# A change to a kernel

A Trainium2 kernel in Tile. Each change is traced through the code before it is run; then its result is given, and at the end why.

## The inputs

The reference program's inputs, by name, type and shape:

~~~text
r_seq: int32 [1024, 50]
r_lengths: int32 [1024]
L0_rec_emb_table: float32 [100001, 128]
L0_rec_gamma: float32 [128]
L0_rec_beta: float32 [128]
~~~

## The kernel

This version passes the check below.

~~~python
from contextlib import ExitStack
import numpy as np
import concourse.bacc as bacc
import concourse.bass as bass
import concourse.tile as tile
from concourse import mybir
from concourse._compat import with_exitstack
from concourse.bass_utils import run_bass_kernel_spmd
from concourse.masks import make_identity
F32 = mybir.dt.float32
BF16 = mybir.dt.bfloat16
F32R = mybir.dt.float32r
I32 = mybir.dt.int32
U32 = mybir.dt.uint32
U8 = mybir.dt.uint8
AF = mybir.ActivationFunctionType
ALU = mybir.AluOpType
P = 128
BN_EPS = 1e-5
V_TH = 1.0
HALF = 1024
KQ = HALF // P
BANK = 512
GROUP = 6
AHEAD = 6
ONLY = 5
TWICE = 2
ASIDE = 2
SHIFT = TWICE + ASIDE
FURTHER = {5: 1, 6: 2}
BY_SYNC = (12, 22, 31, 40, 49)
AT_ONCE = 32
EARLY = 2
SPARED = 120
PICKED = range(42, 97, 3)
TURN = 17
WIDTHS = 4 * [2] + 4 * [3] + 13 * [6]
NARROW, MIDDLE = 4, 8
@with_exitstack
def rec_kernel(
    ctx: ExitStack,
    tc: tile.TileContext,
    seq: bass.AP,
    lengths: bass.AP,
    table: bass.AP,
    gamma: bass.AP,
    beta: bass.AP,
    out: bass.AP,
):
    nc = tc.nc
    B, T = seq.shape
    N, D = table.shape
    NB = B // P
    outs = out.rearrange("(p n) c -> n p c", n=NB)
    assert D == P and B == HALF and T <= P // 2
    ctx.enter_context(tc.manual_schedule())
    const = ctx.enter_context(tc.tile_pool(name="const", bufs=1))
    embp = ctx.enter_context(tc.tile_pool(name="embT", bufs=1))
    rowp = ctx.enter_context(tc.tile_pool(name="rows", bufs=1))
    beside = ExitStack()
    asidep = beside.enter_context(tc.tile_pool(name="aside", bufs=1))
    countA = const.tile([P, P], F32R, tag="countA", name="countA")
    held_rows = const.tile([P, BANK], F32, tag="countB", name="held_rows")
    ids = const.tile([P, B - BANK - P], F32, tag="countC", name="ids")
    ident = const.tile([P, P], F32, tag="ident", name="ident")
    picks = const.tile([P, len(PICKED)], I32, tag="picks", name="picks")
    ends = const.tile([P - SPARED, len(PICKED[::2])], I32, tag="ends", name="ends")
    turned_by = const.tile([TURN, 2], F32, tag="turned_by", name="turned_by")
    parts = -(-N // HALF)
    assert sum(WIDTHS) == parts
    held = AHEAD * GROUP + SHIFT
    rows = {}
    split = {}
    free = []
    def pair(i):
        free.append([embp.tile([P, HALF], F32R, tag=f"{x}{i}", name=f"{x}_{i}") for x in ("hi", "lo")])
    def size(q):
        return min(HALF, N - q * HALF)
    def deep(q):
        return -(-size(q) // KQ)
    def group(g):
        at = g if g < AHEAD else AHEAD - 2 + g % 2
        r = rowp.tile([P, GROUP, HALF], F32, tag=f"rows{at}", name=f"rows_{g}")
        for k in range(GROUP):
            rows[g * GROUP + SHIFT + k if g else k + ASIDE * (k >= TWICE)] = r[:, k, :]
        return r
    runs = table[: N // KQ * KQ, :].rearrange("(n k) d -> n (k d)", k=KQ)
    def turn_by(m):
        nc.gpsimd.indirect_dma_start(
            out=turned_by[:m, :],
            out_offset=None,
            in_=table.rearrange("n (k d) -> (n k) d", d=2),
            in_offset=bass.IndirectOffsetOnAxis(ap=picks[:m, 0:1].bitcast(U32), axis=0),
        )
    def rows_of(r, which, j):
        nc.gpsimd.indirect_dma_start(
            out=r,
            out_offset=None,
            in_=runs,
            in_offset=bass.IndirectOffsetOnAxis(ap=which[: r.shape[0], j : j + 1].bitcast(U32), axis=0),
        )
    def pick(r, q, engine):
        j = PICKED.index(q)
        rows_of(r[:SPARED, :], picks, j)
        if j % 2:
            engine.dma_start(out=r[SPARED:, :], in_=runs[q * P + SPARED : (q + 1) * P, :])
            turn_by(TURN)
        else:
            turn_by(4)
            rows_of(r[SPARED:, :], ends, j // 2)
            turn_by(5)
    def fetch(r, k, q, n):
        engine = nc.sync if q < held else nc.scalar
        n = min(n, parts - q)
        whole = n - (size(q + n - 1) < HALF)
        wide = whole - (whole == n and q + whole - 1 in PICKED)
        if wide:
            engine.dma_start(
                out=r[:, k : k + wide, :],
                in_=table[q * HALF : (q + wide) * HALF, :].rearrange("(q p k) d -> p q (k d)", p=P, k=KQ),
            )
        if wide < whole:
            pick(r[:, k + wide, :], q + wide, engine)
        if whole < n:
            full, rest = divmod(size(parts - 1), KQ)
            c1 = (parts - 1) * HALF
            r = r[:, k + whole, :]
            if rest:
                at = full - full % 32
                nc.vector.memset(r[at : at + 32, :], 0.0)
                engine.dma_start(
                    out=r[full : full + 1, : rest * D],
                    in_=table[c1 + full * KQ : N, :].rearrange("(o k) d -> o (k d)", o=1),
                )
            if full:
                engine.dma_start(
                    out=r[:full, :],
                    in_=table[c1 : c1 + full * KQ, :].rearrange("(p k) d -> p (k d)", k=KQ),
                )
    def turned(q, pt):
        r = rows.pop(q)
        if q == 0:
            nc.vector.memset(r[0:1, :D], 0.0)
        pw = deep(q)
        for k0 in range(0, HALF, P):
            nc.tensor.transpose(pt[:, k0 : k0 + pw], r[:pw, k0 : k0 + D], ident[:pw, :pw])
    def views(q, pt, hi, lo):
        pw = deep(q)
        return (
            pt.rearrange("d (k p) -> d p k", k=KQ)[:, :pw, :],
            hi[:, : pw * KQ].rearrange("d (p k) -> d p k", k=KQ),
            lo[:, : pw * KQ].rearrange("d (p k) -> d p k", k=KQ),
        )
    def prepare(q, pt):
        turned(q, pt)
        split[q] = hi, lo = free.pop(0)
        vp, vh, vl = views(q, pt, hi, lo)
        nc.scalar.copy(vh, vp)
        nc.vector.tensor_tensor(vl, vp, vh.bitcast(F32), ALU.subtract)
    def product(po, q, n, k0, kw):
        kw += kw % 2
        for j, part in enumerate(split[q]):
            nc.tensor.matmul(
                po[:, :kw],
                lhsT=counts[n],
                rhs=part[:, k0 : k0 + kw],
                start=j == 0,
                stop=j == 1,
            )
    def store(n, c0, o):
        nc.sync.dma_start(out=outs[n, :, c0 : c0 + o.shape[1]], in_=o)
    with ExitStack() as ph:
        once = ph.enter_context(tc.tile_pool(name="once", bufs=1))
        lp = ph.enter_context(tc.tile_pool(name="lif", bufs=1))
        sp = ph.enter_context(tc.tile_pool(name="stats", bufs=3))
        up = ph.enter_context(tc.tile_pool(name="uF", bufs=1))
        gp = ph.enter_context(tc.tile_pool(name="gather", bufs=2))
        accp = ph.enter_context(tc.tile_pool(name="acc", bufs=1, space=bass.MemoryType.PSUM))
        vp = ph.enter_context(tc.tile_pool(name="v", bufs=1, space=bass.MemoryType.PSUM))
        idx = once.tile([P, NB, T], I32, tag="idx", name="idx")
        nc.sync.dma_start(out=idx, in_=seq.rearrange("(p n) t -> p n t", n=NB))
        len_i = once.tile([P, NB], I32, tag="len_i", name="len_i")
        nc.sync.dma_start(out=len_i, in_=lengths.rearrange("(p n) -> p n", n=NB))
        r0 = once.tile([P, D], F32, tag="r0", name="r0")
        nc.sync.dma_start(out=r0, in_=table[0:1, :].to_broadcast([P, D]))
        gb = once.tile([P, 2], F32, tag="gb", name="gb")
        nc.sync.dma_start(out=gb[:, 0:1], in_=gamma.rearrange("(d o) -> d o", o=1))
        nc.sync.dma_start(out=gb[:, 1:2], in_=beta.rearrange("(d o) -> d o", o=1))
        first = group(0)
        fetch(first, 0, 0, TWICE)
        spare = asidep.tile([P, ASIDE, HALF], F32, tag="aside", name="spare")
        for k in range(ASIDE):
            rows[TWICE + k] = spare[:, k, :]
        fetch(spare, 0, TWICE, ASIDE)
        fetch(first, TWICE, SHIFT, GROUP - TWICE)
        for g in range(1, EARLY):
            fetch(group(g), 0, g * GROUP + SHIFT, GROUP)
        es = {}
        def gather(t):
            es[t] = gp.tile([P, B], F32, tag="e", name=f"e_{t}")
            for n in range(NB - (t in BY_SYNC)):
                nc.gpsimd.indirect_dma_start(
                    out=es[t][:, n * P : (n + 1) * P],
                    out_offset=None,
                    in_=table,
                    in_offset=bass.IndirectOffsetOnAxis(ap=idx[:, n, t : t + 1].bitcast(U32), axis=0),
                )
        byte_rows = table.rearrange("n d -> (n d)").bitcast(U8)
        row_bytes = 4 * D
        starts = ids[:T, :P].bitcast(I32)
        regs = [nc.sync.alloc_register(f"row{k}") for k in range(AT_ONCE)]
        singles = {}
        def fetch_singles(i):
            t = BY_SYNC[i]
            rows_of = held_rows[:, i % (BANK // P) * P :][:, :P]
            singles[t] = rows_of
            for p0 in range(0, P, AT_ONCE):
                nc.sync.load(regs, starts[t : t + 1, p0 : p0 + AT_ONCE])
                for k, reg in enumerate(regs):
                    at = nc.sync.snap(reg, donate=True, min_val=0, max_val=(N - 1) * row_bytes)
                    nc.sync.dma_start(
                        out=rows_of[p0 + k : p0 + k + 1, :].bitcast(U8),
                        in_=byte_rows[bass.ds(at, row_bytes)].rearrange("(o b) -> o b", o=1),
                    )
        make_identity(nc, ident)
        isz = up.tile([P, NB, P], F32, tag="uF", name="isz")
        rb = up.tile([P, NB, P], F32, tag="uF", name="rb")
        gather(0)
        last_ids = ids[:, P : P + T]
        nc.vector.tensor_copy(last_ids, idx[:, NB - 1, :])
        ips = vp.tile([P, B], F32, tag="v0", name="ips")
        nc.tensor.transpose(ips[:T, :P], last_ids, ident)
        nc.vector.tensor_scalar_mul(starts, ips[:T, :P], float(row_bytes))
        fetch_singles(0)
        nc.vector.memset(isz, 0.0)
        for u in (0, P // 2):
            nc.vector.tensor_single_scalar(isz[:, :, u : u + T], idx, 0.0, ALU.is_equal)
        zps = vp.tile([P, B], F32, tag="v1", name="zps")
        for n in range(NB):
            nc.tensor.transpose(zps[:, n * P : (n + 1) * P], isz[:, n, :], ident)
        zT = once.tile([P, B], F32R, tag="zT", name="zT")
        nc.scalar.copy(zT, zps)
        r0hi = once.tile([P, D], F32R, tag="r0hi", name="r0hi")
        nc.scalar.copy(r0hi, r0)
        r0n = once.tile([P, D], F32, tag="r0n", name="r0n")
        nc.vector.tensor_scalar_mul(r0n, r0hi.bitcast(F32), -1.0)
        up2 = slice(P // 2, P)
        nc.vector.tensor_tensor(r0n[up2, :], r0hi[up2, :].bitcast(F32), r0[up2, :], ALU.subtract)
        sel = once.tile([P, P // 2], F32, tag="sel", name="sel")
        nc.vector.tensor_tensor(sel, ident[:, : P // 2], ident[:, P // 2 :], ALU.add)
        rl = once.tile([P, NB], F32, tag="rl", name="rl")
        nc.vector.tensor_copy(rl, len_i)
        nc.vector.reciprocal(rl, rl)
        nc.vector.tensor_copy(rb, rl.unsqueeze(2).to_broadcast([P, NB, P]))
        rps = vp.tile([P, B], F32, tag="v0", name="rps")
        for n in range(NB):
            nc.tensor.transpose(rps[:, n * P : (n + 1) * P], rb[:, n, :], ident)
        rlen = once.tile([P, B], F32, tag="rlen", name="rlen")
        nc.vector.tensor_copy(rlen, rps)
        hgb = once.tile([P, 3], F32, tag="hgb", name="hgb")
        nc.vector.tensor_scalar_mul(hgb[:, 0:1], gb[:, 0:1], 0.25)
        nc.vector.tensor_scalar_mul(hgb[:, 2:3], gb[:, 0:1], 0.5)
        nc.vector.tensor_scalar_mul(hgb[:, 1:2], gb[:, 1:2], 0.5)
        beta2 = gb[:, 1:2]
        eps = once.tile([P, 1], F32, tag="eps", name="eps")
        nc.vector.memset(eps, BN_EPS)
        less = once.tile([P, 1], F32, tag="less", name="less")
        nc.vector.memset(less, -V_TH)
        count = once.tile([P, B], BF16, tag="count", name="count")
        nc.vector.memset(count, 0.0)
        negv = once.tile([P, B], F32, tag="negv", name="negv")
        nc.vector.memset(negv, 0.0)
        pre = [accp.tile([P, BANK], F32, tag=f"pre{h}", name=f"pre{h}") for h in range(B // BANK)]
        ls = once.tile([P, ONLY, D], F32R, tag="ls", name="ls")
        def only(t):
            k = t % ONLY
            if k == 0:
                n = min(ONLY, T - t)
                nc.vector.tensor_tensor(
                    ls[:, :n, :],
                    r0n.unsqueeze(1).to_broadcast([P, n, D]),
                    sel[:, t : t + n].unsqueeze(2).to_broadcast([P, n, D]),
                    ALU.mult,
                )
            return ls[:, k, :]
        def correct(t, l):
            for h in range(B // BANK):
                nc.tensor.matmul(
                    pre[h],
                    lhsT=l,
                    rhs=zT[:, h * BANK : (h + 1) * BANK],
                    start=t == 0,
                    stop=False,
                    skip_group_check=True,
                )
        def over(t, v):
            d = lp.tile([P, B], BF16, tag="d", name=f"d_{t}")
            nc.scalar.activation(d, v, AF.Identity, bias=less)
            return d
        def rest(d, v, cs):
            nc.vector.scalar_tensor_tensor(negv[:, cs], d[:, cs], 0.0, v[:, cs], ALU.is_ge, ALU.subtract)
        def spiked(out, cs, v):
            nc.vector.scalar_tensor_tensor(out, v, V_TH, count[:, cs], ALU.is_ge, ALU.add)
        whole = slice(0, B)
        halves = [slice(h * BANK, (h + 1) * BANK) for h in range(B // BANK)]
        pieceA, pieceB, pieceC = slice(0, P), slice(P, P + BANK), slice(P + BANK, B)
        warm = accp.tile([P, HALF], F32, tag="po0", name="warm")
        def keep_busy(tile, times):
            for k in range(times):
                nc.tensor.transpose(warm[:, k % KQ * P : (k % KQ + 1) * P], tile, ident)
        v = None
        correct(0, only(0))
        l = only(1)
        gather(1)
        for t in range(T):
            last = t == T - 1
            e = es.pop(t)
            uF = up.tile([P, B], F32, tag="uF", name=f"uF_{t}")
            bs = sp.tile([P, B // BANK, 6], F32, tag="bs", name=f"bs_{t}")
            for h, cs in enumerate(halves):
                for k in range(0, BANK, P):
                    nc.tensor.matmul(
                        pre[h][:, k : k + P],
                        lhsT=singles[t] if h * BANK + k + P == B and t in singles else e[:, h * BANK + k : h * BANK + k + P],
                        rhs=ident,
                        start=False,
                        stop=last,
                        is_transpose=True,
                        skip_group_check=True,
                    )
                    if last and h and k + P < BANK:
                        keep_busy(ident, KQ // 2)
                nc.vector.scalar_tensor_tensor(uF[:, cs], rlen[:, cs], 1.0 / (t + 1), pre[h], ALU.max, ALU.mult)
                nc.vector.bn_stats(bs[:, h, :], uF[:, cs])
            if t + 2 < T:
                gather(t + 2)
            if t in BY_SYNC[:-1]:
                fetch_singles(BY_SYNC.index(t) + 1)
                if t == BY_SYNC[-2]:
                    for g in range(EARLY, AHEAD):
                        fetch(group(g), 0, g * GROUP + SHIFT, GROUP)
            if not last:
                correct(t + 1, l)
            mv = sp.tile([P, 2], F32, tag="mv", name=f"mv_{t}")
            nc.vector.bn_aggr(mv, bs.rearrange("p h s -> p (h s)"))
            r = sp.tile([P, 1], F32, tag="r", name=f"r_{t}")
            nc.scalar.activation(r, mv[:, 1:2], AF.Sqrt, bias=eps)
            if last:
                centred = once.tile([P, P], F32, tag="r0hi", name="centred")
                nc.vector.tensor_scalar(centred, uF[:, :P], mv[:, 0:1], hgb[:, 2:3], ALU.subtract, ALU.mult)
                w = sp.tile([P, 1], F32, tag="w", name="w")
                nc.vector.tensor_scalar_add(w, mv[:, 1:2], BN_EPS)
            else:
                nc.scalar.activation(uF, uF, AF.Identity, bias=mv[:, 0:1], scale=-1.0)
            if t and not last:
                rest(d, v, whole)
            nc.vector.reciprocal(r, r)
            q = sp.tile([P, 1], F32, tag="q", name=f"q_{t}")
            a = sp.tile([P, 1], F32, tag="a", name=f"a_{t}")
            if last:
                nc.vector.tensor_scalar(q, w, r, r, ALU.mult, ALU.mult)
                nc.vector.scalar_tensor_tensor(q, q, 3.0, r, ALU.subtract, ALU.mult)
                vA = once.tile([P, P], F32, tag="r0n", name="vA")
                nc.vector.scalar_tensor_tensor(vA, centred, q, near, ALU.mult, ALU.add)
                nc.vector.scalar_tensor_tensor(countA, vA, -2.0 * V_TH, count[:, pieceA], ALU.is_le, ALU.add)
                nc.vector.tensor_mul(a, q, hgb[:, 0:1])
            else:
                nc.vector.scalar_tensor_tensor(q, mv[:, 1:2], BN_EPS, r, ALU.add, ALU.mult)
                nc.vector.tensor_scalar(q, q, r, 3.0, ALU.mult, ALU.subtract)
                nc.vector.tensor_scalar(a, q, r, hgb[:, 0:1], ALU.mult, ALU.mult)
            def x(vt, cs):
                nc.scalar.activation(vt, uF[:, cs], AF.Identity, bias=hgb[:, 1:2], scale=a)
            def step(vt, cs):
                nc.vector.scalar_tensor_tensor(vt, negv[:, cs], -0.5, vt, ALU.mult, ALU.add)
            if not last:
                vt = vp.tile([P, B], F32, tag=f"v{(t + 1) % 2}", name=f"v_{t}")
                x(vt, whole)
                if t:
                    spiked(count, whole, v)
                step(vt, whole)
                v = vt
                if t == T - 2:
                    spiked(count, whole, v)
                    moved = once.tile([P, P], F32, tag="r0hi", name="moved")
                    nc.vector.tensor_scalar_add(moved, v[:, pieceA], beta2)
                    near = once.tile([P, P], F32, tag="r0", name="near")
                    nc.vector.scalar_tensor_tensor(near, v[:, pieceA], V_TH, moved, ALU.is_ge, ALU.subtract)
                d = over(t, v)
                if t + 2 < T:
                    l = only(t + 2)
                if t in (T - 8, T - 6):
                    q = (t - T + 8) // 2
                    pair(q)
                    prepare(q, vp.tile([P, HALF], F32, tag="v0", name=f"pt_{q}"))
                    if q == TWICE - 1:
                        for k in range(TWICE):
                            rows[GROUP + ASIDE + k] = first[:, k, :]
                        nc.sync.dma_start(
                            out=first[:, :TWICE, :],
                            in_=table[(GROUP + ASIDE) * HALF : (GROUP + SHIFT) * HALF, :].rearrange(
                                "(q p k) d -> p q (k d)", p=P, k=KQ
                            ),
                        )
        countB = const.tile([P, BANK], F32R, tag="countB", name="countB")
        countC = const.tile([P, B - BANK - P], F32R, tag="countC", name="countC")
        counts = [countA]
        counts += [countB[:, k : k + P] for k in range(0, BANK, P)]
        counts += [countC[:, k : k + P] for k in range(0, B - BANK - P, P)]
        keep_busy(near, 2 * KQ)
        for cs in (pieceB, pieceC):
            nc.scalar.activation(uF[:, cs], uF[:, cs], AF.Identity, bias=mv[:, 0:1], scale=-1.0)
        po0 = accp.tile([P, HALF], F32, tag="po0", name="po_0_0")
        po1 = vp.tile([P, HALF], F32, tag="v0", name="po_0_1")
        o0 = gp.tile([P, HALF], F32, tag="e", name="o_0_0")
        o1 = gp.tile([P, HALF], F32, tag="e", name="o_0_1")
        firsts = [(q, po, o, h, cs) for q, po, o in ((0, po0, o0), (1, po1, o1)) for h, cs in enumerate(halves)]
        for q, po, _, h, cs in firsts:
            product(po[:, cs], q, 0, h * BANK, BANK)
        def first_store(q, po, o, h, cs):
            if q and h:
                nc.vector.tensor_scalar_mul(o[:, cs], po[:, cs], 1.0 / T)
            else:
                nc.scalar.mul(o[:, cs], po[:, cs], 1.0 / T)
            store(0, q * HALF + h * BANK, o[:, cs])
        x(pre[1], pieceB)
        rest(d, v, pieceB)
        step(pre[1], pieceB)
        spiked(countB, pieceB, pre[1])
        rest(d, v, pieceC)
        for f in firsts:
            first_store(*f)
        vC = vp.tile([P, B - BANK - P], F32, tag="v1", name="vC")
        x(vC, pieceC)
        step(vC, pieceC)
        spiked(countC, pieceC, vC)
    nc.gpsimd.iota(picks, pattern=[[PICKED.step * P, len(PICKED)]], base=PICKED.start * P, channel_multiplier=1)
    nc.gpsimd.iota(
        ends,
        pattern=[[2 * PICKED.step * P, len(PICKED[::2])]],
        base=PICKED.start * P + SPARED,
        channel_multiplier=1,
    )
    turn_by(5)
    psum = ctx.enter_context(
        tc.tile_pool(name="psum", bufs=4, space=bass.MemoryType.PSUM, reuse_waits="tile")
    )
    opening = ExitStack()
    turn = 1
    blocks = 0
    q0 = 0
    to_split = WIDTHS[0]
    to_fetch = held
    third = None
    def places(at):
        t = rowp.tile([P, GROUP, HALF], F32R, tag=f"rows{at}", name=f"pairs_{at}")
        free.extend((t[:, k, :], t[:, k + 1, :]) for k in range(0, GROUP, 2))
    for c, W in enumerate(WIDTHS):
        if c in (0, NARROW, MIDDLE):
            opening.close()
            if c == NARROW:
                assert third in free
                free.remove(third)
                beside.close()
            where = opening if c < MIDDLE else ctx
            op = where.enter_context(tc.tile_pool(name="o", bufs=1, reuse_waits="tile"))
            if c == 0:
                turns = [(op, f"o{k}", 2) for k in range(4)]
            elif c == NARROW:
                turns = [(op, f"o{k}", 3) for k in (2, 0, 1)]
            else:
                fourth = op.tile([P, 4, HALF], F32R, tag="pairs", name="pairs")
                free.extend((fourth[:, k, :], fourth[:, k + 1, :]) for k in (0, 2))
                turns = [(rowp, "rows2", 6), (op, "o", 6), (rowp, "rows3", 6)]
            blocks = 0
        q1 = q0 + W
        q2 = q1 + (WIDTHS[c + 1] if c + 1 < len(WIDTHS) else 0)
        def ready():
            nonlocal to_split, third
            if to_split < q2 + FURTHER.get(c, 0) and free:
                prepare(to_split, psum.tile([P, HALF], F32, tag="ps", name=f"pt_{to_split}"))
                to_split += 1
                if to_split == SHIFT:
                    t = asidep.tile([P, ASIDE, HALF], F32R, tag="aside", name="third")
                    third = (t[:, 0, :], t[:, 1, :])
                    free.append(third)
                if to_split in (GROUP + SHIFT, 2 * GROUP + SHIFT):
                    places(to_split // GROUP - 1)
        blockwise = [(n, q) for n in range(1 if c == 0 else 0, NB) for q in range(q0, q1)]
        if c == 1:
            blockwise[: 2 * W] = [(n, q) for q in range(q0, q1) for n in range(2)]
        os = {}
        for n, q in blockwise:
            if n not in os:
                pool, tag, most = turns[blocks % len(turns)]
                blocks += 1
                os[n] = pool.tile([P, most * HALF], F32, tag=tag, name=f"o_{c}_{n}")
            o = os[n]
            h0 = (q - q0) * HALF
            hw = size(q)
            po = psum.tile([P, HALF], F32, tag="ps", name=f"po_{n}_{q}")
            for k0 in range(0, hw, BANK):
                product(po[:, k0 : k0 + BANK], q, n, k0, min(BANK, hw - k0))
            ending = n == NB - 1
            if ending and c == 0:
                free.append(split.pop(q))
                ready()
            if turn % 2 == 0:
                nc.vector.tensor_scalar_mul(o[:, h0 : h0 + hw], po[:, :hw], 1.0 / T)
            else:
                nc.scalar.mul(o[:, h0 : h0 + hw], po[:, :hw], 1.0 / T)
            if c or not ending:
                turn += 1
            if c == 0 and n in (1, 2):
                store(n, q * HALF, o[:, h0 : h0 + hw])
            if ending and c:
                free.append(split.pop(q))
                ready()
            if q + 1 < q1:
                continue
            if c or n > 2:
                store(n, q0 * HALF, o[:, : min(N, q1 * HALF) - q0 * HALF])
            if {0: 4, MIDDLE: 0}.get(c, 2) <= n < NB - 1:
                ready()
            if n in (1, 4) and c >= MIDDLE and to_fetch < parts:
                g, k = divmod(to_fetch - SHIFT, GROUP)
                if k or to_split >= (g - 1) * GROUP + SHIFT:
                    if k == 0:
                        r = group(g)
                    fetch(r, k, to_fetch, GROUP // 2)
                    to_fetch += GROUP // 2
        assert to_split >= q2
        q0 = q1
_INS = ["r_seq", "r_lengths", "L0_rec_emb_table", "L0_rec_gamma", "L0_rec_beta"]
def kernel(**inputs):
    nc = bacc.Bacc("TRN2", target_bir_lowering=False, num_devices=1)
    arrays, args = {}, []
    for name in _INS:
        a = np.ascontiguousarray(inputs[name])
        arrays[f"in_{name}"] = a
        args.append(nc.dram_tensor(f"in_{name}", a.shape, mybir.dt.from_np(a.dtype), kind="ExternalInput").ap())
    shape = (inputs["r_seq"].shape[0], inputs["L0_rec_emb_table"].shape[0])
    args.append(nc.dram_tensor("scores", shape, F32, kind="ExternalOutput").ap())
    with tile.TileContext(nc) as tc:
        rec_kernel(tc, *args)
    r = run_bass_kernel_spmd(nc, [arrays], core_ids=[0])
    return r.results[0]["scores"]
~~~

## The check

Each version is built for the chip and then run in the instruction-level simulator with its race detector on. The run must end, and the outputs must be finite and agree with the reference within bounds. A version can fail by a data race, a semaphore race, a deadlock, NaN or inf, wrong values, a read of memory that it has not written, or a refusal by the build. The simulator fills memory that was never written with NaN and refuses most reads of bytes that still belong to an earlier tile. Tile gives a tile its slot at its first write; tiles of one tag take their slots in the order in which the code first writes them, while other ready work may be reordered; a deadlock over slots is found when the kernel is built. The race detector takes semaphore waits and drains, with what follows from them, as order. Queue order serves between TensorE's matmuls and transposes, except in the row-tile case below; on another engine it does not order a compute instruction's write after an earlier compute instruction's read, whatever the distance. It also counts as data races, when nothing orders them, two engines on one PSUM bank and 32-partition quadrant, reads included; two matmuls from different row tiles of one tiling mode into one bank and quadrant; and two Pool instructions in which different Q7 cores both read or both write the same 16 partitions, the cores being counted from each operand's start partition. A wait on an engine's compute instruction covers its earlier compute instructions. Most reads of SBUF or PSUM bytes last written under another tensor's name are refused, padding included.

## Change 1, to the kernel above

~~~diff
--- before.py
+++ after.py
@@ -25,14 +25,15 @@
 AHEAD = 6
 ONLY = 5
 TWICE = 2
-ASIDE = 2
+ASIDE = 3
 SHIFT = TWICE + ASIDE
-FURTHER = {5: 1, 6: 2}
+EMPTIED = {SHIFT + 2 + k: f"two{(k + 2) % GROUP if k < GROUP else k}" for k in range(0, 2 * GROUP, 2)}
+FURTHER = {5: 1, 6: 2, 7: 1}
 BY_SYNC = (12, 22, 31, 40, 49)
 AT_ONCE = 32
 EARLY = 2
 SPARED = 120
-PICKED = range(42, 97, 3)
+PICKED = range(43, 95, 3)
 TURN = 17
 WIDTHS = 4 * [2] + 4 * [3] + 13 * [6]
 NARROW, MIDDLE = 4, 8
@@ -74,6 +75,10 @@
     free = []
     def pair(i):
         free.append([embp.tile([P, HALF], F32R, tag=f"{x}{i}", name=f"{x}_{i}") for x in ("hi", "lo")])
+    def two(k, q):
+        r = rowp.tile([P, 2, HALF], F32, tag=f"two{k}", name=f"two_{q}")
+        rows[q], rows[q + 1] = r[:, 0, :], r[:, 1, :]
+        return r
     def size(q):
         return min(HALF, N - q * HALF)
     def deep(q):
@@ -82,7 +87,7 @@
         at = g if g < AHEAD else AHEAD - 2 + g % 2
         r = rowp.tile([P, GROUP, HALF], F32, tag=f"rows{at}", name=f"rows_{g}")
         for k in range(GROUP):
-            rows[g * GROUP + SHIFT + k if g else k + ASIDE * (k >= TWICE)] = r[:, k, :]
+            rows[g * GROUP + SHIFT + k] = r[:, k, :]
         return r
     runs = table[: N // KQ * KQ, :].rearrange("(n k) d -> n (k d)", k=KQ)
     def turn_by(m):
@@ -151,9 +156,12 @@
             hi[:, : pw * KQ].rearrange("d (p k) -> d p k", k=KQ),
             lo[:, : pw * KQ].rearrange("d (p k) -> d p k", k=KQ),
         )
+    third = None
+    def place_for(q):
+        return next((i for i, p in enumerate(free) if q < NARROW * WIDTHS[0] or p is not third), None)
     def prepare(q, pt):
         turned(q, pt)
-        split[q] = hi, lo = free.pop(0)
+        split[q] = hi, lo = free.pop(place_for(q))
         vp, vh, vl = views(q, pt, hi, lo)
         nc.scalar.copy(vh, vp)
         nc.vector.tensor_tensor(vl, vp, vh.bitcast(F32), ALU.subtract)
@@ -173,7 +181,6 @@
         once = ph.enter_context(tc.tile_pool(name="once", bufs=1))
         lp = ph.enter_context(tc.tile_pool(name="lif", bufs=1))
         sp = ph.enter_context(tc.tile_pool(name="stats", bufs=3))
-        up = ph.enter_context(tc.tile_pool(name="uF", bufs=1))
         gp = ph.enter_context(tc.tile_pool(name="gather", bufs=2))
         accp = ph.enter_context(tc.tile_pool(name="acc", bufs=1, space=bass.MemoryType.PSUM))
         vp = ph.enter_context(tc.tile_pool(name="v", bufs=1, space=bass.MemoryType.PSUM))
@@ -186,14 +193,20 @@
         gb = once.tile([P, 2], F32, tag="gb", name="gb")
         nc.sync.dma_start(out=gb[:, 0:1], in_=gamma.rearrange("(d o) -> d o", o=1))
         nc.sync.dma_start(out=gb[:, 1:2], in_=beta.rearrange("(d o) -> d o", o=1))
-        first = group(0)
+        first = two(0, 0)
         fetch(first, 0, 0, TWICE)
-        spare = asidep.tile([P, ASIDE, HALF], F32, tag="aside", name="spare")
-        for k in range(ASIDE):
+        spare = asidep.tile([P, ASIDE - 1, HALF], F32, tag="aside", name="spare")
+        shared = asidep.tile([P, 2, HALF], F32, tag="shared", name="shared")
+        for k in range(ASIDE - 1):
             rows[TWICE + k] = spare[:, k, :]
-        fetch(spare, 0, TWICE, ASIDE)
-        fetch(first, TWICE, SHIFT, GROUP - TWICE)
-        for g in range(1, EARLY):
+        rows[SHIFT - 1] = shared[:, 0, :]
+        rlen = shared[:, 1, :]
+        fetch(spare, 0, TWICE, ASIDE - 1)
+        fetch(shared, 0, SHIFT - 1, 1)
+        for k in range(2, 2 * GROUP, 2):
+            q = k + ASIDE + 2 * (k >= GROUP)
+            fetch(two(k, q), 0, q, 2)
+        for g in range(2, EARLY):
             fetch(group(g), 0, g * GROUP + SHIFT, GROUP)
         es = {}
         def gather(t):
@@ -223,8 +236,8 @@
                         in_=byte_rows[bass.ds(at, row_bytes)].rearrange("(o b) -> o b", o=1),
                     )
         make_identity(nc, ident)
-        isz = up.tile([P, NB, P], F32, tag="uF", name="isz")
-        rb = up.tile([P, NB, P], F32, tag="uF", name="rb")
+        isz = once.tile([P, NB, P], F32, tag="negv", name="isz")
+        rb = once.tile([P, NB, P], F32, tag="negv", name="rb")
         gather(0)
         last_ids = ids[:, P : P + T]
         nc.vector.tensor_copy(last_ids, idx[:, NB - 1, :])
@@ -255,7 +268,6 @@
         rps = vp.tile([P, B], F32, tag="v0", name="rps")
         for n in range(NB):
             nc.tensor.transpose(rps[:, n * P : (n + 1) * P], rb[:, n, :], ident)
-        rlen = once.tile([P, B], F32, tag="rlen", name="rlen")
         nc.vector.tensor_copy(rlen, rps)
         hgb = once.tile([P, 3], F32, tag="hgb", name="hgb")
         nc.vector.tensor_scalar_mul(hgb[:, 0:1], gb[:, 0:1], 0.25)
@@ -315,7 +327,7 @@
         for t in range(T):
             last = t == T - 1
             e = es.pop(t)
-            uF = up.tile([P, B], F32, tag="uF", name=f"uF_{t}")
+            uF = e
             bs = sp.tile([P, B // BANK, 6], F32, tag="bs", name=f"bs_{t}")
             for h, cs in enumerate(halves):
                 for k in range(0, BANK, P):
@@ -332,8 +344,6 @@
                         keep_busy(ident, KQ // 2)
                 nc.vector.scalar_tensor_tensor(uF[:, cs], rlen[:, cs], 1.0 / (t + 1), pre[h], ALU.max, ALU.mult)
                 nc.vector.bn_stats(bs[:, h, :], uF[:, cs])
-            if t + 2 < T:
-                gather(t + 2)
             if t in BY_SYNC[:-1]:
                 fetch_singles(BY_SYNC.index(t) + 1)
                 if t == BY_SYNC[-2]:
@@ -375,6 +385,8 @@
             if not last:
                 vt = vp.tile([P, B], F32, tag=f"v{(t + 1) % 2}", name=f"v_{t}")
                 x(vt, whole)
+                if t + 2 < T:
+                    gather(t + 2)
                 if t:
                     spiked(count, whole, v)
                 step(vt, whole)
@@ -412,7 +424,7 @@
         po0 = accp.tile([P, HALF], F32, tag="po0", name="po_0_0")
         po1 = vp.tile([P, HALF], F32, tag="v0", name="po_0_1")
         o0 = gp.tile([P, HALF], F32, tag="e", name="o_0_0")
-        o1 = gp.tile([P, HALF], F32, tag="e", name="o_0_1")
+        o1 = once.tile([P, HALF], F32, tag="zT", name="o_0_1")
         firsts = [(q, po, o, h, cs) for q, po, o in ((0, po0, o0), (1, po1, o1)) for h, cs in enumerate(halves)]
         for q, po, _, h, cs in firsts:
             product(po[:, cs], q, 0, h * BANK, BANK)
@@ -450,21 +462,17 @@
     q0 = 0
     to_split = WIDTHS[0]
     to_fetch = held
-    third = None
-    def places(at):
-        t = rowp.tile([P, GROUP, HALF], F32R, tag=f"rows{at}", name=f"pairs_{at}")
-        free.extend((t[:, k, :], t[:, k + 1, :]) for k in range(0, GROUP, 2))
     for c, W in enumerate(WIDTHS):
         if c in (0, NARROW, MIDDLE):
             opening.close()
             if c == NARROW:
-                assert third in free
-                free.remove(third)
+                assert any(p is third for p in free)
+                free[:] = [p for p in free if p is not third]
                 beside.close()
             where = opening if c < MIDDLE else ctx
             op = where.enter_context(tc.tile_pool(name="o", bufs=1, reuse_waits="tile"))
             if c == 0:
-                turns = [(op, f"o{k}", 2) for k in range(4)]
+                turns = [(op, f"o{k}", 2) for k in range(3)]
             elif c == NARROW:
                 turns = [(op, f"o{k}", 3) for k in (2, 0, 1)]
             else:
@@ -472,19 +480,23 @@
                 free.extend((fourth[:, k, :], fourth[:, k + 1, :]) for k in (0, 2))
                 turns = [(rowp, "rows2", 6), (op, "o", 6), (rowp, "rows3", 6)]
             blocks = 0
+        elif c == 2:
+            assert to_split >= SHIFT
+            turns.append((asidep, "shared", 2))
         q1 = q0 + W
         q2 = q1 + (WIDTHS[c + 1] if c + 1 < len(WIDTHS) else 0)
         def ready():
             nonlocal to_split, third
-            if to_split < q2 + FURTHER.get(c, 0) and free:
+            if to_split < q2 + FURTHER.get(c, 0) and place_for(to_split) is not None:
                 prepare(to_split, psum.tile([P, HALF], F32, tag="ps", name=f"pt_{to_split}"))
                 to_split += 1
-                if to_split == SHIFT:
-                    t = asidep.tile([P, ASIDE, HALF], F32R, tag="aside", name="third")
+                if to_split == SHIFT - 1:
+                    t = asidep.tile([P, ASIDE - 1, HALF], F32R, tag="aside", name="third")
                     third = (t[:, 0, :], t[:, 1, :])
                     free.append(third)
-                if to_split in (GROUP + SHIFT, 2 * GROUP + SHIFT):
-                    places(to_split // GROUP - 1)
+                if to_split in EMPTIED:
+                    t = rowp.tile([P, 2, HALF], F32R, tag=EMPTIED[to_split], name=f"pair_{to_split}")
+                    free.append((t[:, 0, :], t[:, 1, :]))
         blockwise = [(n, q) for n in range(1 if c == 0 else 0, NB) for q in range(q0, q1)]
         if c == 1:
             blockwise[: 2 * W] = [(n, q) for q in range(q0, q1) for n in range(2)]
~~~

### Trace

1. The diff in order.
   - Constants: `ASIDE` becomes 3, so `SHIFT` is 5. `EMPTIED` is new, `FURTHER` gains 7:1, and `PICKED` is 43..94.
   - `two(k, q)` makes 8 KiB row tiles, and `group` loses its g=0 case.
   - `place_for` chooses which free pair `prepare` pops; `third` moves up.
   - Pool `up` goes. `isz` and `rb` take tag "negv", `uF` is `e`, `rlen` is half of `shared`, and `o1` takes tag "zT".
   - `gather(t + 2)` moves after `x(vt, whole)`.
   - The score phase gets three `o` tags plus "shared" from c=2, and pairs come from `EMPTIED`.

2. Which row parts are loaded? `two(0,0)` gives 0,1; `spare` gives 2,3; `shared[:,0]` gives 4. The loop k=2,4,6,8,10 gives q=5,7,11,13,15. Parts 9,10 are reloaded into `first`, since `GROUP + ASIDE` = 9 and `GROUP + SHIFT` = 11. Groups 2..5 start at 17, 23, 29, 35 and end at 40, and `held` = 36+5 = 41. No part is missing or doubled. `range(2, EARLY)` is empty, and groups 2..5 are fetched at t=40 as before.

3. Are `rows` views released too early? `EMPTIED` evaluates to 7:two2, 9:two4, 11:two0, 13:two6, 15:two8, 17:two10. Those tags hold (5,6), (7,8), (9,10), (11,12), (13,14), (15,16). Each is fully transposed when `to_split` reaches its key. `third` replaces `spare` at `to_split` = 4, after 2 and 3.

4. Does `assert to_split >= q2` hold? Pair counts by hand:
   - c=0: n=7 splits 2 and 3, reaching 4; free is [third].
   - c=1 (q2=6): 4 goes into third, 5 into the pair returned by part 2; free holds one.
   - c=2 (q2=8): 6, adding two2, then 7; it ends with third and one other free.
   - c=3 (q2=11): 8 skips third, then two4 is added and 9 uses it. At n=7, 10 is split and two0 is added; `to_split` = 11.
   - c=4 (q2=14): free is two after third goes; 11, 12, 13 are split with two6 added in time. At the end 3 are free.
   - c=5 (limit 18): 14..17, with two8 and two10 added; 4 free at the end.
   - c=6 (limit 22): 18..21; 3 free at the end.
   - c=7 (q2=26, limit 27): three early, two at n=7, reaching 27; one free.
   - c=8 (q2=32): `fourth` makes three, giving 30 by n=2, then 32 at n=7; four free.
   - Later trips: four at n=2..5 and two at n=7. The assertion holds throughout.

5. Can `third` be missing at c=4? `split[q] = hi, lo = free.pop(...)` binds the same tuple object, so `is` works. Only q<8 may take it, and parts 0..7 are returned by the end of c=3. The assertion closes it, and `beside.close()` then has no live pair.

6. Can output tiles on row tags overlap live rows? At c=8, n=0 takes rows2 (parts 17..22) with `to_split` = 27. n=2 takes rows3 (23..28): `ready` after n=0 splits 27 and after n=1 splits 28. The last reader is emitted just before the write.

7. Fetch order. `to_fetch` = 41 gives g=6, k=0, and needs `to_split` ≥ 35. That is met at c=9, n=4, after parts 29..34 of rows4 are consumed. Parts 44..46 come at c=10, n=1, and 47 (needs 41) at n=4, where `to_split` is exactly 41. Part 41 is split only at n=5. The last fetch, 95..97, needs 89, met at c=18, n=4, and is read at c=19. There n=3; if part 97 is short, `whole` is 2 and the tail goes to slot 2, and 95, 96 are outside `PICKED`. Fetches end on 43, 46, ..., 94, the members of `PICKED`: 18 columns of picks and 9 of ends, with j//2 at most 8.

8. `uF = e`. Does a DVE write meet a PE read? For h=0 the four transposes read e[:, :512], then DVE reads `pre[0]` and writes e[:, :512]. That write depends on those transposes through both `pre[0]` and the tile. Half 1 still holds gathered rows until its own transposes. On trips 12, 22, 31, 40, 49 chunk 7 is not gathered, but PE reads `singles[t]` there, and DVE writes the chunk before `bn_stats` reads it. No unwritten byte is read.

9. Slots of tag "e", two of them. At t=0, e_0 and e_1 are held and e_2 is first written after `x` of t=0, the final reader of uF_0. A gather in the old place would have preceded later uses of uF; the move removes that. At t=T-2 there is no gather. At the last trip e_{T-1} remains live until `x(vC, pieceC)`, while `o0` needs one slot: e_{T-2}'s, whose last reader is `x` at T-2. `o1` would need another, and uses "zT" instead, last read by `correct(T-1, l)` at trip T-2. No wait cycle forms; Pool waits only on ACT, whose input e_t was gathered earlier.

10. Tag "negv" holds isz, rb, negv, first written in that order. rb waits for the zps transposes of isz, negv's memset for the rps transposes of rb. None is read after its successor is written. Each is 4096 bytes per partition.

11. `shared`: the sync DMA writes half 0 and `tensor_copy(rlen, rps)` writes half 1, disjoint bytes under one name. `rlen` is last read in trip T-1. Part 4 is split at c=1. At c=2 `blocks` is 15, 15 % 4 = 3, so n=0 takes "shared" with `to_split` = 6, after both uses. Both tiles are 8 KiB. At c=1 the interleaved n=0,1 take o1 and o2, distinct.

12. Space. The recurrence phase: rowp was 6×24 = 144 KiB and is 4×24 + 6×8 = 144. asidep grows by 8 KiB, `rlen` and `up` give back 8, and picks and ends shrink by a column each. Score phase c<4: one 8 KiB `o` tag less, `shared` 8 more. After c=4 asidep is closed. No growth.

13. Operands: `rlen` is [P, HALF] and HALF = B; its DVE use pairs SBUF with one PSUM input, starting at partition 0. `fetch(shared, 0, 4, 1)` writes shared[:, 0:1, :]. The reload of `first` covers exactly its two parts, after their transposes. `place_for` during the recurrence sees `third` = None and returns 0.

14. Weighing: the tightest new accesses are the in-place `uF` in the gather buffer, closed by the slot wait of `gather(t + 2)` for the last use of `e_t`, `x(vt, whole)`, and the rows3 reuse, closed by the `ready` at n=1 of c=8. No fault was met in slots, counts, space or order; the forecast is that it passes.

Verdict before the run: it passes the check (chance of passing: 88 in 100).

### Result

The version passed the check. It also gave the right result on a Trainium2 chip.

## Why change 1 passed

A near version deadlocked:

~~~text
DeadlockException: Deadlock detected!
Tile rows_6_5788 (needed by I-5792, InstDMACopy from kernel.py::99) is waiting for a slot of tag 'rows4' of pool 'rows' (bufs=1); all of that tag's slots are held by rows_4_3217.
Tile o_8_2_5293 (needed by I-5299, InstActivation from kernel.py::518) is waiting for a slot of tag 'rows3' of pool 'rows' (bufs=1); all of that tag's slots are held by rows_3_3215.
Tile po_2_24_5318 (needed by I-5319, InstMatmult from kernel.py::169) is waiting for a slot of tag 'ps' of pool 'psum' (bufs=4); all of that tag's slots are held by po_2_20_5294, po_2_21_5300, po_2_22_5306, po_2_23_5312.
[cut]
~~~

From that version to this one (the hunks that bear on the fault; 5 others are left out):

~~~diff
--- before.py
+++ after.py
@@ -28,7 +28,6 @@
 ASIDE = 3
 SHIFT = TWICE + ASIDE
-EMPTIED = {ASIDE + 4: (0, 2), ASIDE + 6: (0, 4), ASIDE + 8: (0, 0)}
-EMPTIED.update((GROUP + SHIFT + k + 2, (1, k)) for k in (0, 2, 4))
-FURTHER = {5: 1, 6: 2}
+EMPTIED = {SHIFT + 2 + k: f"two{(k + 2) % GROUP if k < GROUP else k}" for k in range(0, 2 * GROUP, 2)}
+FURTHER = {5: 1, 6: 2, 7: 1}
 BY_SYNC = (12, 22, 31, 40, 49)
 AT_ONCE = 32
~~~

The tightest place is the first trip with six parts (c = 8). Its third block, `o_8_2`, takes tag "rows3", whose tile `rows_3` holds parts 23 to 28, so part 28 must be transposed before that block's first write. `FURTHER` now has `7: 1`. This lifts the limit in c = 7 from 26 to 27, and the pair freed by the second part of n = 7 lets `to_split` reach 27. In c = 8 the `ready()` of n = 0 then turns part 27, and that of n = 1 turns part 28.

The near version lacked that entry. It had the same keys 7 to 17 in `EMPTIED`, hence the same pair count, and ended c = 7 at 26. n = 0 and n = 1 turned parts 26 and 27. Part 28 was left for the `ready()` of n = 2, which stands behind the writes of `o_8_2`.

The message shows this: `o_8_2` waits on `rows_3`, and four psum slots hold `po_2_20` to `po_2_23`, with `po_2_24` waiting. The wait of `rows_6` on `rows_4` (parts 29 to 34) is likely a consequence, since those parts are turned later still. The deciding rules come from the code's order and from slots being given at first write, in code order within a tag.

The trace in hindsight. The forecast was right. Steps 4 and 6 decided it: "reaching 27; one free" and "`ready` after n=0 splits 27 and after n=1 splits 28". Recounted, both hold; the weighing names the rows3 reuse, though it does not say that one part fewer would deadlock.

Step 9 is false in "Pool waits only on ACT": a slot's release depends on all accessors. For e_t these include PE transposes and DVE's write and `bn_stats`. ACT's `x` comes after them, so no cycle follows.

The counts in steps 2, 3, 7, 11 and 12 recount correctly: 18 and 9 columns, block 15, 144 KiB. The pass settles the doubts about slots and about the in-place `uF`; the chip's result was right in its own run.

To carry over. When output tiles reuse the tag of input rows, count the inputs consumed before each output's first write, at the trip where the width grows. A lookahead one part short there can close a slot cycle.
